# A change to a kernel

A Trainium2 kernel in raw Bass. Each change is traced through the code before it is run; then its result is given, and at the end why.

## The inputs

From the reference program:

~~~python
kernel_name = 'mk_recurrent_d2_jaxref_r8_e2d2df'
~~~

The reference program's inputs, by name, type and shape:

~~~text
L0_attn_x: float32 [2, 2048, 128]
L0_attn_Wq: float32 [128, 128]
L0_attn_bq: float32 [128]
L0_attn_Wk: float32 [128, 128]
L0_attn_bk: float32 [128]
L0_attn_Wv: float32 [128, 128]
L0_attn_bv: float32 [128]
L0_attn_Wo: float32 [128, 128]
L0_attn_bo: float32 [128]
L0_attn_rw: float32 [16, 8, 64]
L0_ffn_Wg: float32 [128, 8]
L0_ffn_W1: float32 [8, 128, 256]
L0_ffn_b1: float32 [8, 256]
L0_ffn_W2: float32 [8, 256, 128]
L0_ffn_b2: float32 [8, 128]
L1_attn_rope_cos: float32 [508, 4]
L1_attn_rope_sin: float32 [508, 4]
L1_attn_wq: float32 [128, 128]
L1_attn_wk: float32 [128, 128]
L1_attn_wv: float32 [128, 128]
L1_attn_wo: float32 [128, 128]
L1_attn_q_norm_w: float32 [8]
L1_attn_k_norm_w: float32 [8]
L1_ffn_Wg: float32 [128, 8]
L1_ffn_bg: float32 [8]
L1_ffn_W1: float32 [8, 128, 512]
L1_ffn_W2: float32 [8, 512, 128]
~~~

## The kernel

This version passes the check below. Parts that the changes do not touch are left out, as marked.

~~~python
from contextlib import ExitStack
import concourse.bass as bass
from concourse import mybir
F32 = mybir.dt.float32
BF16 = mybir.dt.bfloat16
ALU = mybir.AluOpType
ACT = mybir.ActivationFunctionType
X_AXIS = mybir.AxisListType.X
P = 128
BATCH, SEQ, D = 2, 2048, 128
TOK = BATCH * SEQ
TILES = TOK // P
CHUNK = 512
CHUNKS = TOK // CHUNK
TPC = CHUNK // P
# ... lines 16 to 19 left out
EXPERTS = 8
# ... lines 21 to 26 left out
SLOT_TILES = TILES + EXPERTS - 1
SLOTS = SLOT_TILES * P
# ... lines 29 to 40 left out
def stage_semaphores(k, ctx, stage, again=False):
    nc, taken = k.nc, []
    if not again:
        return lambda name: k.whole.enter_context(nc.semaphore(stage + name))
# ... lines 45 to 49 left out
            def _(pool):
                for semaphore in taken:
                    pool.sem_clear(semaphore)
    def sem(name):
        taken.append(ctx.enter_context(nc.semaphore(stage + name)))
        return taken[-1]
    ctx.push(clear)
    return sem
# ... lines 58 to 86 left out
def normalise(k, tag, Wg, wait_gate, rows=None, load=None, x_dram=None):
    nc = k.nc
    x, xnT, bank = k.x, k.xnT, k.bank
    with ExitStack() as ctx:
        sem = stage_semaphores(k, ctx, f"{tag}_")
        xc = ctx.enter_context(nc.sbuf_tensor(f"{tag}_centred", [P, TILES, D], F32))
        sq = rows if rows is not None else ctx.enter_context(nc.sbuf_tensor(f"{tag}_squares", [P, TILES, D], F32))
        st = ctx.enter_context(nc.sbuf_tensor(f"{tag}_stats", [P, 5, TILES], F32))
        total, mean, var, root, rstd = (st[:, i, :] for i in range(5))
        summed, centred, squared, varred, rooted, scaled, normed, turned, evacuated = (
            sem(n) for n in ("summed", "centred", "squared", "varred", "rooted", "scaled", "normed",
                             "turned", "evacuated"))
        block = ctx.enter_context(nc.Block())
# ... lines 100 to 103 left out
            def _(sp):
                if x_dram is not None:
                    k.load_gate(sp)
                    x_tiles = x_dram.rearrange("b (t p) d -> p (b t) d", p=P)
                    for g in range(GROUPS):
                        sp.dma_start(x[:, tiles(g), :], x_tiles[:, tiles(g), :]).then_inc(k.x_in[g], 16)
                load(sp)
        @block.vector
        def _(dve):
            def centre(g):
                if x_dram is not None:
                    dve.wait_ge(k.x_in[g], 16)
                nc.vector.tensor_reduce(total[:, tiles(g)], x[:, tiles(g), :], X_AXIS, ALU.add).then_inc(summed, 1)
                dve.wait_ge(summed, 2 * g + 1)
                nc.vector.tensor_scalar(mean[:, tiles(g)], total[:, tiles(g)], 1.0 / D, None, ALU.mult).then_inc(summed, 1)
                dve.wait_ge(summed, 2 * g + 2)
                nc.vector.tensor_tensor(xc[:, tiles(g), :], x[:, tiles(g), :],
                                        bc(mean[:, tiles(g)].unsqueeze(2), [P, GT, D]), ALU.subtract).then_inc(centred, 1)
            def variance(g):
                dve.wait_ge(squared, g + 1)
                nc.vector.tensor_reduce(total[:, tiles(g)], sq[:, tiles(g), :], X_AXIS, ALU.add).then_inc(varred, 1)
                dve.wait_ge(varred, 2 * g + 1)
                nc.vector.tensor_scalar(var[:, tiles(g)], total[:, tiles(g)], 1.0 / D, LN_EPS, ALU.mult, ALU.add).then_inc(varred, 1)
                dve.wait_ge(rooted, g + 1)
                nc.vector.reciprocal(rstd[:, tiles(g)], root[:, tiles(g)]).then_inc(scaled, 1)
            centre(0)
            for g in range(GROUPS):
                if g + 1 < GROUPS:
                    centre(g + 1)
                variance(g)
        @block.gpsimd
        def _(pool):
            if x_dram is not None:
                constants(k, pool)
            for g in range(GROUPS):
                pool.wait_ge(scaled, g + 1)
                nc.gpsimd.tensor_tensor(sq[:, tiles(g), :], xc[:, tiles(g), :],
                                        bc(rstd[:, tiles(g)].unsqueeze(2), [P, GT, D]), ALU.mult).then_inc(normed, 1)
        @block.scalar
        def _(act):
            def square(g):
                act.wait_ge(centred, g + 1)
                nc.scalar.activation(sq[:, tiles(g), :], xc[:, tiles(g), :], ACT.Square).then_inc(squared, 1)
            def evacuate(g):
                for c in (2 * g, 2 * g + 1):
                    act.wait_ge(turned, c + 1)
                    nc.scalar.activation(xnT[:, c * CHUNK:(c + 1) * CHUNK], bank[:, 1 + c % 7, :], ACT.Copy).then_inc(evacuated, 1)
            square(0)
            for g in range(GROUPS):
                if g + 1 < GROUPS:
                    square(g + 1)
                act.wait_ge(varred, 2 * g + 2)
                nc.scalar.activation(root[:, tiles(g)], var[:, tiles(g)], ACT.Sqrt).then_inc(rooted, 1)
                if g:
                    evacuate(g - 1)
            evacuate(GROUPS - 1)
        @block.tensor
        def _(pe):
            if x_dram is not None:
                pe.wait_ge(k.cleared, k.identities_cleared)
            for g in range(GROUPS):
                pe.wait_ge(normed, g + 1)
                for c in (2 * g, 2 * g + 1):
                    if c >= 7:
                        pe.wait_ge(evacuated, c - 6)
                    for t in range(TPC):
                        mm = nc.tensor.transpose(bank[:, 1 + c % 7, t * P:(t + 1) * P], sq[:, c * TPC + t, :], k.ident[:, :])
                    mm.then_inc(turned, 1)
                if g == 0:
                    wait_gate(pe)
                for c in (2 * g, 2 * g + 1):
                    pe.wait_ge(evacuated, c + 1)
                    for t in range(c * TPC, (c + 1) * TPC):
                        nc.tensor.matmul(bank[:, LOGIT, t * EXPERTS:(t + 1) * EXPERTS], xnT[:, t * P:(t + 1) * P], Wg[:, :],
                                         start=True, stop=True)
def keys_and_routing(k, w, r0, rows, sorted_dram, qT, num_w, den_w, corrections):
    nc = k.nc
    xnT, bank = k.xnT, k.bank
    with ExitStack() as ctx:
        sem = stage_semaphores(k, ctx, "kr_", again=True)
        sb = lambda name, shape, dt=F32: ctx.enter_context(nc.sbuf_tensor(f"kr_{name}", shape, dt))
        RING = 2
        kT = sb("kT", [P, 2, CHUNK])
        v = sb("v", [P, TILES // BATCH, PAIRS, 32])
        feat = sb("feat", [P, RING, 4, CHUNK])
# ... lines 189 to 199 left out
        at = sb("at", [P, SLOT_TILES0])
        one = sb("one", [P, TILES])
        (cleared, q_ready, k_ready, v_ready, q_out, k_out, v_out, feat_ready, feat_out, kv_done, kv_taken, kvT_ready,
         weights_out, sums_ready, sums_out, stepped, exp_ready, exped, hot_ready, counted, slot_ready) = (
            sem(n) for n in ("cleared", "q_ready", "k_ready", "v_ready", "q_out", "k_out", "v_out", "feat_ready",
# ... lines 205 to 207 left out
        block = ctx.enter_context(nc.Block())
        COUNT_BANK, P_BANK, F_BANK, KV_BANK = 0, 1, 3, 7
# ... lines 210 to 214 left out
        def _(sp):
            k.load_late_weights(sp)
        @block.gpsimd
        def _(pool):
            pool.memset(v[:, :, :, 2 * DK + 1:32], 0.0).then_inc(cleared, 1)
            pool.memset(v[:, :, :, 2 * DK:2 * DK + 1], 1.0).then_inc(cleared, 1)
            pool.memset(eps[:, :], EPS).then_inc(cleared, 1)
            pool.memset(num_w[:, :, :, :], 0.0).then_inc(cleared, 1)
            pool.memset(den_w[:, :, :, :], 0.0).then_inc(cleared, 1)
            pool.wait_ge(k.zeros0_stored, 16 * ZERO_STORES)
            for i in range(2):
                pool.wait_ge(slot_ready, i + 1)
                for t in range(TILES):
                    pool.indirect_dma_start(sorted_dram, bass.IndirectOffsetOnAxis(ap=r0.slot[i][:, t:t + 1], axis=0),
                                            rows[:, t, :], None).then_inc(scattered, 16)
            pool.wait_ge(scattered, 16 * 2 * TILES)
        @block.tensor
        def _(pe):
            k.wait_weights(pe)
            def project(n):
                at = n * CHUNK
                x_in = xnT[:, at:at + CHUNK]
# ... lines 237 to 243 left out
                for t in range(TPC):
                    mm = nc.tensor.matmul(bank[:, P_BANK + (3 * n + 2) % 2, t * P:(t + 1) * P], xnT[:, at + t * P:at + (t + 1) * P],
                                          w.Wv[:, :], start=True, stop=True)
                mm.then_inc(v_ready, 1)
            def features(u):
                pe.wait_ge(k_out, u // 2 + 1)
                for i in range(2):
                    for r in range(4):
# ... lines 252 to 255 left out
                        mm = nc.tensor.matmul(bank[:, F_BANK + r, i * 256:(i + 1) * 256], kT[rows32, u // 2 % 2, at:at + P],
                                              w.rw[rows32, 256 * r:256 * (r + 1)], start=True, stop=True)
                        if i == 1:
                            mm.then_inc(feat_ready, 1)
            def keys_values(u):
# ... lines 261 to 265 left out
                for i in range(2):
                    tile = (2 * u + i) % (TILES // BATCH)
                    for half in range(2):
                        for j in range(4):
                            pair = 4 * half + j
                            at = i * 256 + pair % 2 * P
                            mm = nc.tensor.matmul(bank[32 * j:32 * j + 32, KV_BANK, half * P:(half + 1) * P], v[:, tile, pair, :],
                                                  feat[:, u % RING, pair // 2, at:at + P], start=(first and i == 0 and half == 0),
                                                  stop=(last and i == 1), tile_position=(0, 32 * j), skip_group_check=True)
                mm.then_inc(kv_done, 1)
            def turn(b):
                pe.wait_ge(kv_taken, b + 1)
                pe.wait_ge(slot_ready, 1)
                for half in range(2):
                    at = (2 * b + half) * P
                    mm = nc.tensor.transpose(bank[:, COUNT_BANK, at:at + P], kvT[:, b, half * P:(half + 1) * P], k.ident[:, :])
                mm.then_inc(kvT_ready, 1)
# ... lines 283 to 300 left out
            for b in range(BATCH):
                for i, weight in enumerate((num_w, den_w)):
                    for s in range(2):
                        for j in range(4):
                            mm = nc.tensor.matmul(bank[32 * j:32 * j + 32, KV_BANK, 2 * b + i:2 * b + i + 1], weight[:, b, 2 * j + s, :],
                                                  eps[:, :], start=(s == 0), stop=(s == 1), tile_position=(0, 32 * j))
            mm.then_inc(sums_ready, 1)
        @block.scalar
        def _(act):
# ... lines 310 to 312 left out
            def take(n):
                act.wait_ge(q_ready, n + 1)
                nc.scalar.activation(qT[:, n * CHUNK:(n + 1) * CHUNK], bank[:, P_BANK + 3 * n % 2, :], ACT.Identity,
# ... lines 316 to 333 left out
        def _(dve):
# ... lines 335 to 443 left out
            def last_steps():
# ... lines 445 to 450 left out
                cp(r0.weight_at[:, :], at[:, :])
# ... lines 452 to 466 left out
def sorted_pairs_of_experts(k, WB, r0, sorted_dram, made_dram):
    nc = k.nc
    bank = k.bank
    R = 3
    HB = HIDDEN0 // P
# ... lines 472 to 474 left out
    TR = 3
    with ExitStack() as ctx:
        sem = stage_semaphores(k, ctx, "ep_", again=True)
        sb = lambda name, shape, dt=F32: ctx.enter_context(nc.sbuf_tensor(f"ep_{name}", shape, dt))
        slots = sb("slots", [P, SLOT_TILES0, D])
        slotsT = sb("slotsT", [P, TR, CHUNK])
        wt = sb("weights", [P, R, STRIDE0])
        hT = sb("hT", [P, R, HB * P])
        x_in = [sem(f"x_in{g}") for g in range(NG)]
        (x_turned, xT_out, w_ready, h_ready, h_out, y_ready, y_out, made_stored) = (
            sem(n) for n in ("x_turned", "xT_out", "w_ready", "h_ready", "h_out", "y_ready", "y_out", "made_stored"))
        block = ctx.enter_context(nc.Block())
        H_BANK, Y_BANK, T_BANK = 0, 3, 6
        dram_tiles = lambda d, g: d[FROM[g] * P:FROM[g + 1] * P, :].rearrange("(j p) d -> p j d", p=P)
        group = lambda g: slots[:, FROM[g]:FROM[g + 1], :]
        W2_AT, B1_AT, B2_AT = HIDDEN0, HIDDEN0 + HB * D, HIDDEN0 + HB * D + HB
        @block.sync
        def _(sp):
            for g in range(NG):
                sp.dma_start(group(g), dram_tiles(sorted_dram, g)).then_inc(x_in[g], 16)
            for g in range(NG):
                sp.wait_ge(y_out, FROM[g + 1])
                sp.dma_start(dram_tiles(made_dram, g), group(g)).then_inc(made_stored, 16)
            sp.wait_ge(made_stored, 16 * NG)
        @block.tensor
        def _(pe):
            k.wait_late(pe)
            def turn(n):
                pe.wait_ge(x_in[next(g for g in range(NG) if FROM[g + 1] > n * TPC)], 16)
                if n >= 2:
                    pe.wait_ge(xT_out, n - 1)
                for i in range(TPC):
                    mm = nc.tensor.transpose(bank[:, T_BANK + n % 2, i * P:(i + 1) * P], slots[:, n * TPC + i, :], k.ident[:, :])
                mm.then_inc(x_turned, 1)
            def hidden(j):
                u = j % R
                pe.wait_ge(w_ready, j + 1)
                pe.wait_ge(xT_out, j // TPC + 1)
                if j >= R:
                    pe.wait_ge(h_out, HB * (j - R + 1))
                for i in range(HB):
                    mm = nc.tensor.matmul(bank[:, H_BANK + u, i * P:(i + 1) * P], wt[:, u, i * P:(i + 1) * P],
                                          slotsT[:, j // TPC % TR, j % TPC * P:(j % TPC + 1) * P], start=True, stop=True)
                mm.then_inc(h_ready, 1)
            def made(j):
                u = j % R
                pe.wait_ge(h_out, HB * (j + 1))
                if j >= R:
                    pe.wait_ge(y_out, j - R + 1)
                for i in range(HB):
                    mm = nc.tensor.matmul(bank[:, Y_BANK + u, 0:D], hT[:, u, i * P:(i + 1) * P], wt[:, u, W2_AT + i * D:W2_AT + (i + 1) * D],
                                          start=(i == 0), stop=(i == HB - 1))
                mm.then_inc(y_ready, 1)
            turn(0)
            turn(1)
            hidden(0)
            for j in range(SLOT_TILES0):
                if j % TPC == 1 and j // TPC + 2 < NT:
                    turn(j // TPC + 2)
                if j + 1 < SLOT_TILES0:
                    hidden(j + 1)
                made(j)
        @block.vector
        def _(dve):
            k.wait_late(dve)
            def weights_of(j):
                return dve.value_load(r0.weight_at[0:1, j:j + 1], min_val=0, max_val=(EXPERTS - 1) * STRIDE0)
            def fetch(j, at):
                nc.vector.tensor_copy(wt[:, j % R, :], WB[:, bass.ds(at, STRIDE0)]).then_inc(w_ready, 1)
            for j in range(R - 1):
                fetch(j, weights_of(j))
            ahead = weights_of(R - 1)
            for j in range(SLOT_TILES0):
                if j + R - 1 < SLOT_TILES0:
                    if j:
                        dve.wait_ge(y_out, j)
                    fetch(j + R - 1, ahead)
                if j + R < SLOT_TILES0:
                    ahead = weights_of(j + R)
                dve.wait_ge(y_ready, j + 1)
                dve.wait_ge(x_turned, j // TPC + 1)
                nc.vector.tensor_tensor(slots[:, j, :], bank[:, Y_BANK + j % R, 0:D], wt[:, j % R, B2_AT:B2_AT + D], ALU.add).then_inc(y_out, 1)
        @block.scalar
        def _(act):
            def take(n):
                act.wait_ge(x_turned, n + 1)
                if n >= TR:
                    act.wait_ge(h_ready, (n - TR + 1) * TPC)
                nc.scalar.activation(slotsT[:, n % TR, :], bank[:, T_BANK + n % 2, :], ACT.Copy).then_inc(xT_out, 1)
            def relu(j):
                u = j % R
                act.wait_ge(h_ready, j + 1)
                if j >= R:
                    act.wait_ge(y_ready, j - R + 1)
                for i in range(HB):
                    nc.scalar.activation(hT[:, u, i * P:(i + 1) * P], bank[:, H_BANK + u, i * P:(i + 1) * P], ACT.Relu,
                                         bias=wt[:, u, B1_AT + i:B1_AT + i + 1]).then_inc(h_out, 1)
# ... lines 572 to 579 left out
def queries_and_gate(k, w, r0, made_dram, qT, num_w, den_w, corrections, y):
    nc = k.nc
    bank = k.bank
    with ExitStack() as ctx:
        sem = stage_semaphores(k, ctx, "qg_", again=True)
        sb = lambda name, shape, dt=F32: ctx.enter_context(nc.sbuf_tensor(f"qg_{name}", shape, dt))
        RING = 2
        feat = sb("feat", [P, RING, 4, CHUNK])
        den = sb("den", [P, 2, CHUNK])
        outT = sb("outT", [P, 2, CHUNK])
        product = sb("product", [P, 2, CHUNK])
        gathered = [k.whole.enter_context(nc.semaphore(f"qg_gathered{n}")) for n in range(CHUNKS)]
        (feat_ready, feat_out, sums_ready, den_out, inverted, out_ready, s_ready, s_out, scaled, summed, gate_ready, gated, added) = (
            sem(n) for n in ("feat_ready", "feat_out", "sums_ready", "den_out", "inverted", "out_ready", "s_ready", "s_out",
                             "scaled", "summed", "gate_ready", "gated", "added"))
        block = ctx.enter_context(nc.Block())
        F_BANK, N_BANK, D_BANK, S_BANK = 0, 4, 6, 7
        @block.gpsimd
        def _(pool):
            for t in range(TILES):
                for i in range(2):
                    pool.indirect_dma_start(y[i][:, t, :], None, made_dram,
                                            bass.IndirectOffsetOnAxis(ap=r0.slot[i][:, t:t + 1], axis=0)).then_inc(gathered[t // TPC], 16)
        @block.tensor
        def _(pe):
            def features(n, s):
                m = 2 * n + s
                for r in range(4):
# ... lines 608 to 611 left out
                    nc.tensor.matmul(bank[:, F_BANK + r, :], w.rw[rows32, pair * P:(pair + 1) * P], qT[rows32, n * CHUNK:(n + 1) * CHUNK],
                                     start=True, stop=True).then_inc(feat_ready, 1)
            def sums(n, s):
# ... lines 615 to 621 left out
                for weight, to in ((num_w, N_BANK + n % 2), (den_w, D_BANK)):
                    for j in range(4):
                        mm = nc.tensor.matmul(bank[32 * j:32 * j + 32, to, :], weight[:, b, 2 * j + s, :], feat[:, m % RING, j, :],
                                              start=(s == 0), stop=(s == 1), tile_position=(0, 32 * j))
                mm.then_inc(sums_ready, 1)
            def project(n):
# ... lines 628 to 630 left out
                for t in range(TPC):
                    mm = nc.tensor.matmul(bank[:, S_BANK, t * P:(t + 1) * P], outT[:, n % 2, t * P:(t + 1) * P], w.Wo[:, :],
                                          start=True, stop=True)
                mm.then_inc(s_ready, 1)
# ... lines 635 to 721 left out
SLOT_GROUPS = ((0, 13), (13, 26), (26, TILES), (TILES, SLOT_TILES))
# ... lines 723 to 733 left out
def route_and_operands(k, w, bg, rows, r, sorted_dram, slots_of, U, V):
    nc = k.nc
    bank, xnT = k.bank, k.xnT
# ... lines 737 to 741 left out
    R = 2
    QK = 2 * D
    with ExitStack() as ctx:
        sem = stage_semaphores(k, ctx, "ro_")
        sb = lambda name, shape, dt=F32: ctx.enter_context(nc.sbuf_tensor(f"ro_{name}", shape, dt))
# ... lines 747 to 753 left out
        past = sb("past", [P, SLOT_TILES, EXPERTS])
        at = sb("at", [P, SLOT_TILES])
# ... lines 756 to 765 left out
        stepped, exped, logits_read, exp_ready, sum_ready, sum_done, hot_ready, counted, slot_ready = (
            sem(n) for n in ("stepped", "exped", "logits_read", "exp_ready", "sum_ready", "sum_done", "hot_ready", "counted",
                             "slot_ready"))
        (norm_made, norm_turned, row_step, projected, squared, summed, stat, rooted, inverted, scaled, v_out, rope_step, roped, turned, hi,
         rest_out, mid, lo) = (
            sem(n) for n in ("norm_made", "norm_turned", "row_step", "projected", "squared", "summed", "stat", "rooted", "inverted",
                             "scaled", "v_out", "rope_step", "roped", "turned", "hi", "rest_out", "mid", "lo"))
        scattered = k.whole.enter_context(nc.semaphore("ro_scattered"))
        block = ctx.enter_context(nc.Block())
        wide = [P, TILES, EXPERTS]
        NW = TILES * EXPERTS
        SUM_BANK, COUNT_BANK = 6, 7
        V_BANK, T_BANK = 2, 6
# ... lines 779 to 786 left out
        def _(sp):
            sp.wait_ge(scattered, 16 * TILES)
            for i, (a, b) in enumerate(SLOT_GROUPS):
                sp.dma_start(slots_of(a, b), sorted_dram[a * P:b * P, :].rearrange("(j p) d -> p j d", p=P)).then_inc(k.slots_in[i], 16)
        @block.gpsimd
        def _(pool):
            pool.wait_ge(k.zeros_stored, 16 * 8)
            pool.wait_ge(slot_ready, 1)
            for t in range(TILES):
                pool.indirect_dma_start(sorted_dram, bass.IndirectOffsetOnAxis(ap=r.slot[:, t:t + 1], axis=0),
                                        rows[:, t, :], None).then_inc(scattered, 16)
        @block.tensor
        def _(pe):
            k.wait_late(pe)
            def project(g):
# ... lines 802 to 804 left out
                for t in range(TG):
                    at = g * COLS + t * P
                    nc.tensor.matmul(bank[:, first_bank(g) + t, 0:QK], xnT[:, at:at + P], w.wqkv[:, 0:QK], start=True, stop=True)
                    mm = nc.tensor.matmul(bank[:, first_bank(g) + V_BANK, t * P:(t + 1) * P], xnT[:, at:at + P], w.wqkv[:, QK:3 * D],
                                          start=True, stop=True)
                mm.then_inc(projected, 1)
            def turn(g):
# ... lines 812 to 817 left out
                for t in range(TG):
                    for i in range(2):
                        mm = nc.tensor.transpose(turned_bank(g)[:, i, t * P:(t + 1) * P], qk[:, g % R, t, i * D:(i + 1) * D], k.ident[:, :])
                mm.then_inc(turned, 1)
# ... lines 822 to 825 left out
            for i in range(2):
                mm = nc.tensor.transpose(bank[:, SUM_BANK, i * P:(i + 1) * P], norm[:, i * D:(i + 1) * D], k.ident[:, :])
            mm.then_inc(norm_turned, 1)
# ... lines 829 to 881 left out
        def _(dve):
# ... lines 883 to 936 left out
            step(tt(past[:, :, :], bc(k.number[:, 0:SLOT_TILES].unsqueeze(2), [P, SLOT_TILES, EXPERTS]), bc(end.unsqueeze(1), [P, SLOT_TILES, EXPERTS]), ALU.is_ge))
            step(red(at[:, :], past[:, :, :], X_AXIS, ALU.add))
            step(ts(at[:, :], at[:, :], float(EXPERTS - 1), float(r.hidden), ALU.min, ALU.mult))
            cp(r.weight_at[:, :], at[:, :])
            step(tt(p[:, :, :], p[:, :, :], hot[:, :, :], ALU.mult))
            red(col[:, :], p[:, :, :].rearrange("p t e -> p e t"), X_AXIS, ALU.add).then_inc(sum_ready, 1)
            dve.wait_ge(sum_done, 1)
            step(ts(col[:, :], bank[:, SUM_BANK, 0:EXPERTS], EPS, None, ALU.add))
            step(nc.vector.reciprocal(col[:, :], col[:, :]))
            step(tt(p[:, :, :], p[:, :, :], bc(col[:, :].unsqueeze(1), wide), ALU.mult))
            step(ts(p[:, :, :], p[:, :, :], float(TOK), None, ALU.mult))
            red(r.gate[:, :], p[:, :, :], X_AXIS, ALU.add)
            dve.wait_ge(norm_made, 2)
            for i in range(2):
                for odd in range(2):
                    of = bc(norm[:, i * D + odd:i * D + DK:2].unsqueeze(1), [P, TPC, DK // 2])
                    for m, f in enumerate((w.cos, w.sin)):
                        tt(factors[:, i, 2 * odd + m], f[:, :, :], of, ALU.mult).then_inc(row_step, 1)
            steps = 0
            def statistics(g):
                dve.wait_ge(squared, g + 1)
                total = st[:, g % R, 0]
                red(total, by_head(squares[:, g % R]), X_AXIS, ALU.add).then_inc(summed, 1)
                dve.wait_ge(summed, g + 1)
                ts(total, total, 1.0 / DK, EPS, ALU.mult, ALU.add).then_inc(stat, 1)
            def scale(g):
                dve.wait_ge(rooted, g + 1)
                rstd = st[:, g % R, 2]
                nc.vector.reciprocal(rstd, st[:, g % R, 1]).then_inc(inverted, 1)
                dve.wait_ge(inverted, g + 1)
                if g >= R:
                    dve.wait_ge(turned, g - R + 1)
                tt(by_head(qk[:, g % R]), by_head(plain(g)), bc(rstd.unsqueeze(3), [P, TG, 2 * HEADS, DK]), ALU.mult).then_inc(scaled, 1)
            def rope(g):
                nonlocal steps
                dve.wait_ge(row_step, 10)
                dve.wait_ge(scaled, g + 1)
                at = g % ROPED * TG
                for i in range(2):
                    a = by_head(qk[:, g % R, :, i * D:(i + 1) * D])
                    x0, x1 = a[:, :, :, 0:DK:2], a[:, :, :, 1:DK:2]
                    cos0, sin0, cos1, sin1 = (bc(factors[:, i, m, at:at + TG, :].unsqueeze(2), [P, TG, HEADS, DK // 2]) for m in range(4))
                    for m, (x, f) in enumerate(((x0, cos0), (x1, sin1), (x0, sin0), (x1, cos1))):
                        tt(rot[:, m, i], x, f, ALU.mult).then_inc(rope_step, 1)
                steps += 8
                dve.wait_ge(rope_step, steps)
                for i in range(2):
                    a = by_head(qk[:, g % R, :, i * D:(i + 1) * D])
                    tt(a[:, :, :, 0:DK:2], rot[:, 0, i], rot[:, 1, i], ALU.subtract)
                    ins = tt(a[:, :, :, 1:DK:2], rot[:, 2, i], rot[:, 3, i], ALU.add)
                ins.then_inc(roped, 1)
            def remainder(g):
                dve.wait_ge(hi, g + 1)
                if g >= R:
                    dve.wait_ge(lo, g - R + 1)
                if turns(g):
                    tt(rest[:, g % R], turned_bank(g), of_part(g, 0), ALU.subtract).then_inc(rest_out, 1)
                else:
                    for i in range(2):
                        ins = nc.vector.scalar_tensor_tensor(rest[:, g % R, i], turned_bank(g)[:, i], of_row[:, i:i + 1], of_part(g, 0)[:, i],
                                                             ALU.mult, ALU.subtract)
                    ins.then_inc(rest_out, 1)
            def third(g):
                dve.wait_ge(mid, g + 1)
                tt(of_part(g, 2), rest[:, g % R], of_part(g, 1), ALU.subtract).then_inc(lo, 1)
            statistics(0)
            scale(0)
            for g in range(NG):
                if g + 1 < NG:
                    statistics(g + 1)
                remainder(g)
                if g + 1 < NG:
                    scale(g + 1)
                    if turns(g + 1):
                        rope(g + 1)
                third(g)
def sorted_experts(k, tag, W1, W2, r, made_dram, slots_of, slotsT, U):
    nc = k.nc
    bank = k.bank
    HB = r.hidden // P
    R = 3
# ... lines 1018 to 1028 stand in the diff
        T_BANKS = 8 - T_BANK
        NT = -(-SLOT_TILES // TPC)
        TR = TOK // CHUNK
        in_turn = lambda n: range(n * TPC, min((n + 1) * TPC, SLOT_TILES))
        group_of = lambda j: next(i for i, (a, b) in enumerate(SLOT_GROUPS) if a <= j < b)
        slot = lambda j: slots_of(j, j + 1).rearrange("p a d -> p (a d)")
        @block.sync
        def _(sp):
            sp.wait_ge(rows_ready, 4)
            for pair in range(2):
                for i in range(2):
                    load_rows(k, sp, U, pair, i, (k.q_loaded, k.k_loaded)[i][pair])
            for a, b in SLOT_GROUPS:
                sp.wait_ge(y_out, b)
                sp.dma_start(made_dram[a * P:b * P, :].rearrange("(j p) d -> p j d", p=P), slots_of(a, b)).then_inc(k.made_stored, 16)
            sp.wait_ge(k.made_stored, 16 * len(SLOT_GROUPS))
        @block.tensor
        def _(pe):
            def turn(n):
                if n >= T_BANKS:
                    pe.wait_ge(xT_out, n - T_BANKS + 1)
                for i in range(group_of(in_turn(n)[0]), group_of(in_turn(n)[-1]) + 1):
                    pe.wait_ge(k.slots_in[i], 16)
                for j in in_turn(n):
# ... lines 1053 to 1088 stand in the diff
                pool.memset(k.queries[par][:, :], 0.0).then_inc(rows_cleared, 1)
                pool.memset(k.keys[par][:, :], 0.0).then_inc(rows_cleared, 1)
                pool.memset(k.values[par][:, :, :, DK + 1:32], 0.0).then_inc(rows_cleared, 1)
                pool.memset(k.values[par][:, :, :, DK:DK + 1], 1.0).then_inc(rows_cleared, 1)
            pool.wait_ge(rows_cleared, 8)
# ... lines 1094 to 1109 stand in the diff
                act.wait_ge(x_turned, n + 1)
                if n >= TR:
                    act.wait_ge(h_ready, (n - TR + 1) * TPC)
                cols = len(in_turn(n)) * P
                at = n % TR * CHUNK
                nc.scalar.activation(slotsT[:, at:at + cols], bank[:, T_BANK + n % T_BANKS, 0:cols], ACT.Copy).then_inc(xT_out, 1)
            def relu(j):
                act.wait_ge(h_ready, j + 1)
                if j >= R:
                    act.wait_ge(y_ready, j - R + 1)
                nc.scalar.activation(hT[:, j % R, :], bank[:, H_BANK + j % R, 0:HB * P], ACT.Relu).then_inc(h_out, 1)
            def keep(j):
                act.wait_ge(y_ready, j + 1)
                act.wait_ge(x_turned, j // TPC + 1)
                nc.scalar.activation(slot(j), bank[:, Y_BANK + j % R, 0:D], ACT.Copy).then_inc(y_out, 1)
            take(0)
            take(1)
            relu(0)
            for j in range(SLOT_TILES):
                if j % TPC == 1 and j // TPC + 2 < NT:
                    take(j // TPC + 2)
                if j + 1 < SLOT_TILES:
                    relu(j + 1)
                keep(j)
def invert_sums(k, dve, pair):
    dve.wait_ge(k.sums_in[pair % 2], 16 * (SEQ // CHUNK) * (pair // 2 + 1))
    if pair >= 2:
        dve.wait_ge(k.inv_stored[pair % 2], 16 * (pair // 2))
    k.nc.vector.reciprocal(k.inverses[:, pair % 2, :], k.sums[:, pair % 2, :]).then_inc(k.inv_ready, 1)
def store_inverses(k, sp, inverses_dram, pair):
    sp.wait_ge(k.inv_ready, pair + 1)
    sp.dma_start(inverses_dram[pair].rearrange("c h (a i) -> (c h a) i", i=32), k.inverses[:, pair % 2, :]).then_inc(k.inv_stored[pair % 2], 16)
def load_inverses(k, sp, inverses_dram, scale_rows, pair):
    b, p = divmod(pair, PAIRS)
    for h in range(2):
        to = 2 * DK * p + DK * h
        sp.dma_start(scale_rows[to:to + DK, b * SEQ:(b + 1) * SEQ].rearrange("e (c t) -> e c t", t=256), inverses_dram[pair, :, h, :].partition_broadcast(DK)).then_inc(k.scales_in[b], 16)
def softmax_attention(k, U, V, attnT, scale_rows, inverses_dram, gather):
    nc = k.nc
    bank = k.bank
    NK = SEQ // P
    QC = SEQ // CHUNK
    NPAIRS = BATCH * PAIRS
    NCHUNKS = NPAIRS * QC
    S = 2 * NK
    WIDE = 2
    PER_TILE = QC // WIDE
    UNITS = 2 * TPC * PER_TILE
    HALF = CHUNK // 2
    R = 3
    MR = 4 // WIDE
    S_BANK, M_BANK, O_BANK = 0, 3, 7
    PR = 16
    G = 4
    AHEAD = 24
    FIRST_SCORES = G
    COPY_AT = 4
    SR = 2 * QC
    GATHERED = TILES // (2 * QC)
    with ExitStack() as ctx:
        sem = stage_semaphores(k, ctx, "at_")
        sb = lambda name, shape, dt=F32: ctx.enter_context(nc.sbuf_tensor(f"at_{name}", shape, dt))
        queries, keys, values = k.queries, k.keys, k.values
        probs = k.shared[:, :].rearrange("p (n t) -> p n t", n=PR)
        tops = sb("tops", [P, 2, 2 * TPC, PER_TILE])
        neg = sb("neg", [P, 2 * TPC])
        left = sb("left", [P, 2, 2 * TPC])
        shift = sb("shift", [P, P], BF16)
        shiftT = sb("shiftT", [P, 2, P], BF16)
        sumsT = sb("sumsT", [P, SR, HALF])
        (cleared, copy_allowed, v_loaded, m_ready, m_out, neg_ready, shift_step, shift_ready, s_ready,
         p_ready, p_used, sums_out) = (
            sem(n) for n in ("cleared", "copy_allowed", "v_loaded", "m_ready", "m_out", "neg_ready", "shift_step", "shift_ready",
                             "s_ready", "p_ready", "p_used", "sums_out"))
        shift_in, turned = ([sem(f"{n}{par}") for par in range(2)] for n in ("shift_in", "turned"))
        attn_in, sums_in, inv_ready = k.attn_in, k.sums_in, k.inv_ready
        attn_until = lambda n: 16 * 4 * (n % (NCHUNKS // BATCH) // 2 + 1)
        q_loaded, k_loaded = k.q_loaded, k.k_loaded
        later_keys = [sem(f"later_keys{par}") for par in range(2)]
        block = ctx.enter_context(nc.Block())
# ... lines 1190 to 1197 left out
        def _(sp):
            def place_shifts(m):
# ... lines 1200 to 1205 left out
                for i in range(PARTS):
                    sp.dma_start(queries[pair % 2][SHIFT + i:P:HEAD_ROWS, c * CHUNK:(c + 1) * CHUNK].rearrange("h (t p) -> h t p", t=TPC),
                                 shiftT[2 * TPC * i:2 * TPC * (i + 1), m % 2, :]).then_inc(shift_in[m % 2], 16)
            def place_sums(n):
# ... lines 1210 to 1214 left out
                for j in range(4):
                    q, h = divmod(j, 2)
                    to = 2 * DK * p + DK * h
                    at = b * SEQ + c * CHUNK + q * HALF
# ... lines 1219 to 1240 left out
        def _(pool):
# ... lines 1242 to 1288 left out
            for c in range(QC):
                of = slice(c * CHUNK, (c + 1) * CHUNK)
                nc.gpsimd.tensor_tensor(attnT[:, of], attnT[:, of], scale_rows[:, of], ALU.mult).then_inc(k.attn_scaled, 1)
        @block.tensor
        def _(pe):
# ... lines 1294 to 1297 left out
            def maximum(m, a):
# ... lines 1299 to 1311 left out
                mm = nc.tensor.matmul(bank[:, unit_bank(u) + a % WIDE, :], queries[pair % 2][rows, at:at + P],
                                      keys[pair % 2][rows, kb * CHUNK:(kb + 1) * CHUNK], start=True, stop=True)
                if a % WIDE == WIDE - 1:
                    mm.then_inc(m_ready, 1)
            def score(n, s):
# ... lines 1317 to 1322 left out
                nc.tensor.matmul(bank[:, bank_of(n, s), :], keys[pair % 2][rows, at:at + P],
                                 queries[pair % 2][rows, c * CHUNK:(c + 1) * CHUNK], start=True, stop=True).then_inc(s_ready, 1)
            def weigh(n, g, half):
# ... lines 1326 to 1333 left out
                for j in range(4):
                    q, h = divmod(j, 2)
                    s = G * g + 2 * h + half
                    mm = nc.tensor.matmul(bank[32 * j:32 * j + 32, O_BANK, 0:HALF], values[pair % 2][:, kt, h, :],
                                          probs[:, s % PR, q * HALF:(q + 1) * HALF], start=(kt == 0), stop=(kt == NK - 1),
                                          tile_position=(0, 32 * j), skip_group_check=True)
                if half == 1:
                    mm.then_inc(p_used, 1)
# ... lines 1342 to 1347 left out
            for n in range(NCHUNKS):
                last = n == NCHUNKS - 1
                ahead = (n + 1) * S + AHEAD
                for s in range(FIRST_SCORES, S if last else S + FIRST_SCORES):
                    score(n + s // S, s % S)
                    if ahead < NCHUNKS * S:
                        maximum(*divmod(ahead, S))
                        ahead += 1
# ... lines 1356 to 1365 left out
        def _(act):
            def exponential(n, s):
                act.wait_ge(s_ready, n * S + s + 1)
                groups = n * (S // G) + s // G + 1 - PR // G
                if s % G == 0 and groups > 0:
                    act.wait_ge(p_used, groups)
                nc.scalar.activation(probs[:, s % PR, :], bank[:, bank_of(n, s), :], ACT.Exp).then_inc(p_ready, 1)
            def take_sums(n):
                act.wait_ge(p_used, (n + 1) * (S // G))
                if n >= 2:
                    act.wait_ge(attn_in[(n - 2) // (NCHUNKS // BATCH)][n % 2], attn_until(n - 2))
                if n >= SR:
                    act.wait_ge(inv_ready, (n - SR) // QC + 1)
                nc.scalar.activation(sumsT[:, n % SR, :], bank[:, O_BANK, 0:HALF], ACT.Copy).then_inc(sums_out, 1)
            for n in range(NCHUNKS):
                for s in range(S):
                    exponential(n, s)
                    if s == COPY_AT - 1 and n:
                        take_sums(n - 1)
            take_sums(n)
        @block.vector
        def _(dve):
            def negate(m):
                if m:
                    dve.wait_ge(shift_ready, m)
                dve.wait_ge(m_out, (m + 1) * UNITS)
                nc.vector.tensor_reduce(neg[:, :], tops[:, m % 2], X_AXIS, ALU.max, negate=True).then_inc(neg_ready, 1)
            for m in range(NCHUNKS):
                for u in range(UNITS):
                    h, qt, kb = maximum_of(u * WIDE)
                    at = unit_bank(m * UNITS + u)
                    dve.wait_ge(m_ready, m * UNITS + u + 1)
                    nc.vector.tensor_reduce(tops[:, m % 2, h * TPC + qt, kb // WIDE:kb // WIDE + 1],
                                            bank[:, at:at + WIDE, :].rearrange("p b n -> p (b n)"), X_AXIS, ALU.max).then_inc(m_out, 1)
                    if u == 0 and m:
                        negate(m - 1)
                    if u == 1 and m >= 3 + QC and (m - 3) % QC == 0:
                        invert_sums(k, dve, (m - 3) // QC - 1)
            negate(m)
def finish(k, w, attnT, scale_rows, inverses_dram, g_rows, r, out_dram):
    nc = k.nc
    bank = k.bank
    GB = SEQ // CHUNK
    NG = BATCH * GB
    NPAIRS = BATCH * PAIRS
    R = 8
    with ExitStack() as ctx:
        sem = stage_semaphores(k, ctx, "fin_")
        product = k.shared[:, 0:4 * CHUNK].rearrange("p (n t) -> p n t", n=4)
        g_ready, projected, gated, added = (sem(n) for n in ("g_ready", "projected", "gated", "added"))
        block = ctx.enter_context(nc.Block())
# ... lines 1417 to 1419 left out
        def _(pe):
            for n in range(NG):
                pe.wait_ge(k.attn_scaled, n + 1)
                for t in range(TPC):
                    at = n * CHUNK + t * P
                    mm = nc.tensor.matmul(bank[:, n % R, t * P:(t + 1) * P], attnT[:, at:at + P], w.woT[:, :], start=True, stop=True)
                mm.then_inc(projected, 1)
        @block.gpsimd
        def _(pool):
            for par in range(2):
                pool.wait_ge(k.attn_in[1][par], 16 * 4 * PAIRS * GB // 2)
            pool.wait_ge(k.scales_in[1], 16 * 2 * PAIRS)
            for n in range(GB, NG):
                of = slice(n * CHUNK, (n + 1) * CHUNK)
                nc.gpsimd.tensor_tensor(attnT[:, of], attnT[:, of], scale_rows[:, of], ALU.mult).then_inc(k.attn_scaled, 1)
        @block.scalar
        def _(act):
            for n in range(NG):
                if n % 2 == 0:
                    act.wait_ge(r.gathered[n * TPC // GT], 16 * GT)
                for t in tiles(n):
                    ins = nc.scalar.activation(g_rows[:, t, :], g_rows[:, t, :], ACT.Silu, scale=r.gate[:, t:t + 1])
                ins.then_inc(g_ready, 1)
        @block.vector
        def _(dve):
            flat = lambda a, n: a[:, n * TPC:(n + 1) * TPC, :].rearrange("p t d -> p (t d)")
            for n in range(NG):
                if n == 1:
                    invert_sums(k, dve, NPAIRS - 1)
                dve.wait_ge(projected, n + 1)
                dve.wait_ge(g_ready, n + 1)
                if n >= 4:
                    dve.wait_ge(added, n - 3)
                nc.vector.tensor_tensor(product[:, n % 4, :], bank[:, n % R, :], flat(g_rows, n), ALU.mult).then_inc(gated, 1)
                dve.wait_ge(gated, n + 1)
                nc.vector.tensor_tensor(flat(k.x, n), flat(k.x, n), product[:, n % 4, :], ALU.add).then_inc(added, 1)
        @block.sync
        def _(sp):
            store_inverses(k, sp, inverses_dram, NPAIRS - 1)
            for par in range(2):
                sp.wait_ge(k.inv_stored[par], 16 * NPAIRS // 2)
            for pair in range(NPAIRS - 2, NPAIRS):
                load_inverses(k, sp, inverses_dram, scale_rows, pair)
            for n in range(NG):
                sp.wait_ge(added, n + 1)
                sp.dma_start(out_tiles[:, n * TPC:(n + 1) * TPC, :], k.x[:, n * TPC:(n + 1) * TPC, :]).then_inc(k.stored, 16)
            sp.wait_ge(k.stored, 16 * NG)
def build(nc, a, out):
    with ExitStack() as whole:
        def sb(ctx, name, shape, dt=F32):
            return ctx.enter_context(nc.sbuf_tensor(name, shape, dt))
# ... lines 1471 to 1473 left out
        k.bank = whole.enter_context(nc.psum_tensor("bank", [P, 8, CHUNK], F32))
# ... lines 1475 to 1491 left out
        k.before = sb(whole, "before", [P, P])
# ... lines 1493 to 1507 left out
        def gather(pool, t):
            pool.indirect_dma_start(g_rows[:, t, :], None, made_dram,
                                    bass.IndirectOffsetOnAxis(ap=r.slot[:, t:t + 1], axis=0)).then_inc(r.gathered[t // GT], 16)
        r.hidden = a["L1_ffn_W1"].shape[2]
        r.gate = sb(whole, "gate1", [P, TILES])
        r.slot = sb(whole, "slot", [P, TILES], mybir.dt.uint32)
        r.weight_at = sb(whole, "weight_at", [P, SLOT_TILES], mybir.dt.int32)
# ... lines 1515 to 1532 left out
        r0.weight_at = sb(first, "pair_weight_at", [P, SLOT_TILES0], mybir.dt.int32)
# ... lines 1534 to 1588 left out
        k.experts_in = whole.enter_context(nc.semaphore("block1_experts_in"))
        def load_experts(sp):
            sp.dma_start(W11.rearrange("p (e h) -> p e h", e=EXPERTS), a["L1_ffn_W1"].rearrange("e d h -> d e h")).then_inc(k.experts_in, 16)
            sp.dma_start(W21.rearrange("p (n d) -> p n d", d=D), a["L1_ffn_W2"].rearrange("e (b p) d -> p (e b) d", p=P)).then_inc(k.experts_in, 16)
# ... lines 1593 to 1595 left out
        more_slots = sb(whole, "more_slots", [P, SLOT_TILES - TILES, D])
# ... lines 1597 to 1636 left out
~~~

## The check

Each version is built for the chip and then run in the instruction-level simulator with its race detector on. The run must end, and the outputs must be finite and agree with the reference within bounds. A version can fail by a data race, a semaphore race, a deadlock, NaN or inf, wrong values, a read of memory that it has not written, or a refusal by the build. The simulator fills memory that was never written with NaN and refuses most reads of bytes that still belong to an earlier tile.

## Change 1, to the kernel above

~~~diff
--- before.py
+++ after.py
@@ -1018,11 +1018,9 @@
     with ExitStack() as ctx:
         sem = stage_semaphores(k, ctx, f"{tag}_")
         sb = lambda name, shape, dt=F32: ctx.enter_context(nc.sbuf_tensor(f"{tag}_{name}", shape, dt))
-        w1 = sb("w1", [P, R, r.hidden])
-        w2 = sb("w2", [P, R, HB * D])
         hT = sb("hT", [P, R, HB * P])
-        (rows_cleared, rows_ready, x_turned, xT_out, w1_ready, w2_ready, h_ready, h_out, y_ready, y_out) = (
-            sem(n) for n in ("rows_cleared", "rows_ready", "x_turned", "xT_out", "w1_ready", "w2_ready", "h_ready", "h_out", "y_ready",
+        (rows_cleared, rows_ready, x_turned, xT_out, h_ready, h_out, y_ready, y_out) = (
+            sem(n) for n in ("rows_cleared", "rows_ready", "x_turned", "xT_out", "h_ready", "h_out", "y_ready",
                              "y_out"))
         block = ctx.enter_context(nc.Block())
         H_BANK, Y_BANK, T_BANK = 0, R, 2 * R
@@ -1053,36 +1051,40 @@
                     at = j % TPC * P
                     mm = nc.tensor.transpose(bank[:, T_BANK + n % T_BANKS, at:at + P], slot(j), k.ident[:, :])
                 mm.then_inc(x_turned, 1)
-            def hidden(j):
+            def weights_of(j):
+                return pe.value_load(r.weight_at[0:1, j:j + 1], min_val=0, max_val=(EXPERTS - 1) * r.hidden)
+            def hidden(j, at):
                 u = j % R
-                pe.wait_ge(w1_ready, j + 1)
                 pe.wait_ge(xT_out, j // TPC + 1)
                 if j >= R:
                     pe.wait_ge(h_out, j - R + 1)
-                at = j // TPC % TR * CHUNK + j % TPC * P
+                slots = j // TPC % TR * CHUNK + j % TPC * P
                 for i in range(HB):
-                    mm = nc.tensor.matmul(bank[:, H_BANK + u, i * P:(i + 1) * P], w1[:, u, i * P:(i + 1) * P],
-                                          slotsT[:, at:at + P], start=True, stop=True)
+                    mm = nc.tensor.matmul(bank[:, H_BANK + u, i * P:(i + 1) * P], W1[:, bass.ds(at + i * P, P)],
+                                          slotsT[:, slots:slots + P], start=True, stop=True)
                 mm.then_inc(h_ready, 1)
-            def made(j):
+            def made(j, at):
                 u = j % R
                 pe.wait_ge(h_out, j + 1)
-                pe.wait_ge(w2_ready, j + 1)
                 if j >= R:
                     pe.wait_ge(y_out, j - R + 1)
                 for i in range(HB):
-                    mm = nc.tensor.matmul(bank[:, Y_BANK + u, 0:D], hT[:, u, i * P:(i + 1) * P], w2[:, u, i * D:(i + 1) * D],
+                    mm = nc.tensor.matmul(bank[:, Y_BANK + u, 0:D], hT[:, u, i * P:(i + 1) * P], W2[:, bass.ds(at + i * D, D)],
                                           start=(i == 0), stop=(i == HB - 1))
                 mm.then_inc(y_ready, 1)
+            pe.wait_ge(k.experts_in, 32)
+            at = weights_of(0)
             turn(0)
             turn(1)
-            hidden(0)
+            hidden(0, at)
             for j in range(SLOT_TILES):
+                ahead = weights_of(j + 1) if j + 1 < SLOT_TILES else None
                 if j % TPC == 1 and j // TPC + 2 < NT:
                     turn(j // TPC + 2)
                 if j + 1 < SLOT_TILES:
-                    hidden(j + 1)
-                made(j)
+                    hidden(j + 1, ahead)
+                made(j, at)
+                at = ahead
         @block.gpsimd
         def _(pool):
             for par in range(2):
@@ -1094,16 +1096,6 @@
             for par in range(2):
                 pool.memset(k.keys[par][SHIFT:SHIFT + PARTS, :], 1.0).then_inc(rows_ready, 1)
                 pool.memset(k.keys[par][HEAD_ROWS + SHIFT:HEAD_ROWS + SHIFT + PARTS, :], 1.0).then_inc(rows_ready, 1)
-        @block.vector
-        def _(dve):
-            dve.wait_ge(k.experts_in, 32)
-            for j in range(SLOT_TILES):
-                u = j % R
-                at = dve.value_load(r.weight_at[0:1, j:j + 1], min_val=0, max_val=(EXPERTS - 1) * r.hidden)
-                if j >= R:
-                    dve.wait_ge(y_ready, j - R + 1)
-                nc.vector.tensor_copy(w1[:, u, :], W1[:, bass.ds(at, r.hidden)]).then_inc(w1_ready, 1)
-                nc.vector.tensor_copy(w2[:, u, :], W2[:, bass.ds(at, HB * D)]).then_inc(w2_ready, 1)
         @block.scalar
         def _(act):
             def take(n):
~~~

### Trace

1. The hunks in order:
 - Allocation: `w1` and `w2` go from `sorted_experts`, with semaphores `w1_ready` and `w2_ready`.
 - Tensor: `weights_of` is new and reads `r.weight_at` into a PE value. `hidden` and `made` take `at`. The stationary operand of the first product becomes `W1[:, bass.ds(at + i * P, P)]`, and the moving operand of the second becomes `W2[:, bass.ds(at + i * D, D)]`. A wait on `k.experts_in` is added, and `ahead` carries the next value.
 - Vector: the whole block goes, with its `experts_in` wait, its `y_ready` wait and the two copies.

2. Names. The tuple on the left now holds rows_cleared, rows_ready, x_turned, xT_out, h_ready, h_out, y_ready, y_out, which is eight. The names on the right are the same eight in the same order. No printed line of the function still uses `w1_ready`, `w2_ready`, `w1` or `w2`. In `hidden`, the local `slots` is an integer and does not hide `slot`. `turn` assigns its own local `at`, so the outer `at` survives `turn(0)` and `turn(1)`.

3. Offsets. `TILES` is 32, so `SLOT_TILES` is 39. The stored value is `min(count, 7) * r.hidden`. W11 is loaded as `p (e h)`, so expert e starts at column e * hidden. Block i covers e * hidden + 128i to +128. With e = 7 and i = HB - 1 the end is 8 * hidden, the end of the loaded range. W21 is `p (n d)` with n = e * HB + b. Expert e starts at e * HB * 128 = e * hidden, because D = P = 128. Block i adds 128i. These are the same columns that the old copies placed at `i * P` and `i * D`.

4. Which expert goes with which tile? Before the loop, `at` is value 0 and `hidden(0, at)` uses it. At j = 0, `ahead` is value 1, `hidden(1, ahead)` and `made(0, at)` run, then `at` becomes value 1. At j = 17, `ahead` is value 18, used by `hidden(18)`, and `made(17)` uses value 17. At j = 38, `ahead` is None, `hidden` is skipped and `made(38, at)` uses value 38. No call receives None, and each pair matches.

5. Writers of the new reads. Both weight tensors come by two DMAs, each adding 16 to `k.experts_in`. `pe.wait_ge(k.experts_in, 32)` is the full total of both, and it stands before the first matmul of the stage. The Trainium skill says in DMA: Bandwidth & Descriptors that only the full increment shows that all data has landed. Here the total of 32 cannot be met with either DMA partial, as the two contribute 16 each. The removed vector wait had the same value, so the count is attainable. The call to `load_experts` is left out, but it is not among the printed sync lines of this stage, and PE waiting longer blocks no increment it needs from there.

6. `r.weight_at` is written by `cp(r.weight_at[:, :], at[:, :])` in the vector block of `route_and_operands`. The read now happens on PE. Is there an order between them? The writer is in an earlier `nc.Block()` whose context closes before this stage's block opens, and the reader here used to be another instruction stream's load with no extra semaphore. More concretely, the vector `cp` precedes many later vector operations up to `third`, with waits on other engines between, and the earlier block's exit separates the stages across engines. The other buffers crossing stages, such as `slots_of` and `r.gate`, also rely on that boundary between different engines. No unordered access follows.

7. Buffer reuse without the removed waits. The `y_ready` wait protected only the copied rings, which no longer exist. H banks: `hidden(3)` waits `h_out >= 1`, so relu(0) has read bank 0; `hidden(38)` waits 36, relu(35). Y banks: `made(3)` waits `y_out >= 1`, and `made(38)` waits 36. `hT`: relu(j) waits `y_ready >= j - 2`. The `slotsT` ring: TR = 8, take(8) waits `h_ready >= 4`, take(9) waits 8. None of these went through the vector engine.

8. PSUM. With R = 3, H banks are 0 to 2, Y banks 3 to 5 and T banks 6 and 7. Turn(2) waits `xT_out >= 1`, so bank 6 has been evacuated. `keep` and `relu` touch banks only after `y_ready` and `h_ready`. Column groups in one H bank each use `start=True, stop=True`, with no open accumulation. The Y product keeps `start=(i == 0)`, one group per bank. No bank conflict arises.

9. Deadlock. At j = 0, PE needs `xT_out >= 1` for `hidden(0)`; scalar take(0) needs only `x_turned >= 1`. At j = 1, `turn(2)` waits `xT_out >= 1`, supplied already. `hidden(2)` needs no ring wait. `made(1)` needs relu(1), which scalar issues before keep(0). `made(0)` has preceded keep(0) with its `y_ready`. At the end `made(38)` needs relu(38), issued in the j = 37 trip before keep(37). PE then has nothing left, and scalar and sync finish. The chain closes.

10. Can W1 or W2 be overwritten while PE reads? The printed writers of SBUF in the stage are the pool memsets on queries, keys and values, the sync row loads, scalar writes to `slotsT`, `hT` and `slot`. The old vector copies read the same two tensors until tile 38, with no order against the memsets or row loads. PE reads stay inside the stage: sync waits `y_out` 39, which follows the last `made`. Allocations of W11 and W21 are left out, but their columns were live in this stretch already.

11. Operand legality. PE reads SBUF for both operands, and both slices have step 1 and 128 columns. The new form is a register-held start for the stationary side and the moving side. Offsets are multiples of 128 elements, so fp32 alignment holds. The Trainium skill does not say that such a matmul operand is refused. Register demand: two loaded values live at once, plus sums for HB blocks, over 39 tiles. The pair stage on the vector engine also keeps an `ahead` value and unrolls more loads, though without added offsets. This remains the uncertain part.

12. Space shrinks by R * (hidden + HB * D) * 4 bytes per partition. Arithmetic on the same fp32 weights is unchanged.

13. The riskiest new access is PE's register-addressed read of `W1` and `W2`. Its data is closed by `pe.wait_ge(k.experts_in, 32)` and its bounds by step 3. The remaining doubt is a builder refusal over dynamic operands or registers on PE. The forecast is that it passes.

Verdict before the run: it passes the check (chance of passing: 80 in 100).

### Result

The version was refused by the build.

~~~text
AssertionError: a register-held lhsT / LDWEIGHTS address is not supported with float32 operands
  line 1596, in build: sorted_experts(k, "ffn1", W11, W21, r, made_dram, slots_of, k.xnT, U)
  line 1043, in sorted_experts: @block.tensor
  line 1079, in _: hidden(0, at)
  line 1063, in hidden: mm = nc.tensor.matmul(bank[:, H_BANK + u, i * P:(i + 1) * P], W1[:, bass.ds(at + i * P, P)],
~~~

## Trying a fix

The message says that a float32 matmul cannot take its stationary operand from a register-held address. It arises at `hidden(0, at)`: `at` comes from `pe.value_load`, and the change put `W1[:, bass.ds(at + i * P, P)]` in the `lhsT` place, where the static `w1[:, u, ...]` stood. `W1` is float32 by the copies it fed. Step 11 named the doubt but let it pass. Swapping the operands would turn the product into slots by hidden columns, while `made` needs `hT` with hidden columns on partitions. So `hidden` needs a static copy: the `w1` ring, its semaphore and the vector copy must return. `made` holds `W2` as the moving operand, which the message does not cover, so its direct read and the removal of `w2` stay. No other changed line has a dynamic stationary operand.

~~~diff
--- before.py
+++ after.py
@@ -1019,7 +1019,8 @@
         sem = stage_semaphores(k, ctx, f"{tag}_")
         sb = lambda name, shape, dt=F32: ctx.enter_context(nc.sbuf_tensor(f"{tag}_{name}", shape, dt))
+        w1 = sb("w1", [P, R, r.hidden])
         hT = sb("hT", [P, R, HB * P])
-        (rows_cleared, rows_ready, x_turned, xT_out, h_ready, h_out, y_ready, y_out) = (
-            sem(n) for n in ("rows_cleared", "rows_ready", "x_turned", "xT_out", "h_ready", "h_out", "y_ready",
+        (rows_cleared, rows_ready, x_turned, xT_out, w1_ready, h_ready, h_out, y_ready, y_out) = (
+            sem(n) for n in ("rows_cleared", "rows_ready", "x_turned", "xT_out", "w1_ready", "h_ready", "h_out", "y_ready",
                              "y_out"))
         block = ctx.enter_context(nc.Block())
@@ -1054,6 +1055,7 @@
             def weights_of(j):
                 return pe.value_load(r.weight_at[0:1, j:j + 1], min_val=0, max_val=(EXPERTS - 1) * r.hidden)
-            def hidden(j, at):
+            def hidden(j):
                 u = j % R
+                pe.wait_ge(w1_ready, j + 1)
                 pe.wait_ge(xT_out, j // TPC + 1)
                 if j >= R:
@@ -1061,5 +1063,5 @@
                 slots = j // TPC % TR * CHUNK + j % TPC * P
                 for i in range(HB):
-                    mm = nc.tensor.matmul(bank[:, H_BANK + u, i * P:(i + 1) * P], W1[:, bass.ds(at + i * P, P)],
+                    mm = nc.tensor.matmul(bank[:, H_BANK + u, i * P:(i + 1) * P], w1[:, u, i * P:(i + 1) * P],
                                           slotsT[:, slots:slots + P], start=True, stop=True)
                 mm.then_inc(h_ready, 1)
@@ -1077,5 +1079,5 @@
             turn(0)
             turn(1)
-            hidden(0, at)
+            hidden(0)
             for j in range(SLOT_TILES):
                 ahead = weights_of(j + 1) if j + 1 < SLOT_TILES else None
@@ -1083,5 +1085,5 @@
                     turn(j // TPC + 2)
                 if j + 1 < SLOT_TILES:
-                    hidden(j + 1, ahead)
+                    hidden(j + 1)
                 made(j, at)
                 at = ahead
@@ -1097,4 +1099,12 @@
                 pool.memset(k.keys[par][SHIFT:SHIFT + PARTS, :], 1.0).then_inc(rows_ready, 1)
                 pool.memset(k.keys[par][HEAD_ROWS + SHIFT:HEAD_ROWS + SHIFT + PARTS, :], 1.0).then_inc(rows_ready, 1)
+        @block.vector
+        def _(dve):
+            dve.wait_ge(k.experts_in, 32)
+            for j in range(SLOT_TILES):
+                at = dve.value_load(r.weight_at[0:1, j:j + 1], min_val=0, max_val=(EXPERTS - 1) * r.hidden)
+                if j >= R:
+                    dve.wait_ge(y_ready, j - R + 1)
+                nc.vector.tensor_copy(w1[:, j % R, :], W1[:, bass.ds(at, r.hidden)]).then_inc(w1_ready, 1)
         @block.scalar
         def _(act):
~~~

Every stationary operand in `sorted_experts` now has a static address. The copy into `w1` for tile j waits for `made(j - 3)`, which follows the last read of that slot in `hidden(j - 3)` and precedes `hidden(j)`, so the ring neither races nor deadlocks. Space stays below the original by the `w2` ring. The nine semaphore names match. The remaining risk is a second refusal, over the register-held moving operand `W2` or over registers on PE. Chance of passing: 81 in 100.

The patched version passed the check.

The run confirms that static `w1` and moving-side `W2` build and pass the check; it was not run on a chip. The patch cures the fault but gives up the direct read of `W1`. Waiting on `y_ready` is later than the slot's last read in `hidden(j - 3)` needs. The first try's "`W1` is float32 by the copies it fed" proves nothing, since a copy may convert; the message gives the dtype.

## Why change 1 failed

The deciding rule is the builder's own: a float32 matmul takes its stationary operand only at an address fixed at build time. Before the change, the register-held slice of `W1` was the input of a vector `tensor_copy`, and the matmul read `w1[:, u, i * P:(i + 1) * P]`. The limits, the alignment and the semaphore counts play no part.

On a chip. The build refuses this version, so no program exists and nothing reaches a chip.

The trace in hindsight. Step 11 went wrong. It asks whether the operands are legal and treats not having met a ban as leave to go on. That is no test, and the alignment argument beside it does not concern this rule. Step 13 names the builder's doubt over dynamic operands, yet the forecast is still a pass.

The step treated the two sides alike. The printed code gave a warning: in both expert stages of the passing kernel, the register-held slice appears only in a vector `tensor_copy`, into `w1`, `w2` or `wt`, and every printed matmul takes build-time offsets. That pattern proves no ban, but it made the stationary and the moving side two new forms, each with its own risk.

Step 6 is also wrong in part. It calls the old reader "another instruction stream's load", but the writer `cp` and the old `dve.value_load` both stood in vector blocks. It also says that `slots_of` relies on the block boundary, but `turn` waits for those loads with `pe.wait_ge(k.slots_in[i], 16)`. The patched version reads `r.weight_at` on PE as well as on the vector engine, and passes.

To carry over. When a change replaces a staged copy by a register-addressed slice in a float32 matmul, check the stationary and the moving operand separately: here the build refused the register-held `lhsT`, and accepted the register-held moving operand.
